# A change to a kernel

A Trainium2 kernel in raw Bass. Each change is traced through the code before it is run; then its result is given, and at the end why.

## The inputs

From the reference program:

~~~python
kernel_name = 'mk_adaln_d1_jaxref_r8_a5ae19'
~~~

The reference program's inputs, by name, type and shape:

~~~text
L0_attn_x: float32 [2, 1024, 128]
L0_attn_in_proj_f: float32 [512, 128]
L0_attn_conv_w_f: float32 [256, 4]
L0_attn_conv_b_f: float32 [256]
L0_attn_x_proj_f: float32 [96, 256]
L0_attn_dt_w_f: float32 [256, 64]
L0_attn_dt_b_f: float32 [256]
L0_attn_A_log_f: float32 [256, 16]
L0_attn_D_f: float32 [256]
L0_attn_out_proj_f: float32 [128, 256]
L0_attn_in_proj_b: float32 [512, 128]
L0_attn_conv_w_b: float32 [256, 4]
L0_attn_conv_b_b: float32 [256]
L0_attn_x_proj_b: float32 [96, 256]
L0_attn_dt_w_b: float32 [256, 64]
L0_attn_dt_b_b: float32 [256]
L0_attn_A_log_b: float32 [256, 16]
L0_attn_D_b: float32 [256]
L0_attn_out_proj_b: float32 [128, 256]
L0_attn_ln_w: float32 [128]
L0_attn_ln_b: float32 [128]
L0_ffn_Wg: float32 [8, 128]
L0_ffn_W1: float32 [8, 128, 512]
L0_ffn_b1: float32 [8, 512]
L0_ffn_W2: float32 [8, 512, 128]
L0_ffn_b2: float32 [8, 128]
L0_c: float32 [2, 128]
L0_wmod: float32 [128, 768]
~~~

## The kernel

This version passes the check below. Parts that the changes do not touch are left out, as marked.

~~~python
import numpy as np
import concourse.bass as bass
from concourse import mybir
from contextlib import ExitStack
NB, L, D = 2, 1024, 128
DI, DS, DC, DR = 256, 16, 4, 64
E, TOPK, F = 8, 64, 512
P = 128
NH = DI // P
NBLK = L // P
CH = 512
NCH = L // CH
BPC = CH // P
XD = DR + 2 * DS
NU = 2 * NB
NG = NU * DS
NT = NG * NH
PAD = DC - 1
FC = F // P
NPAIR = E // 2
EPS = 1e-5
NBIAS = 2 * NH
WPARTS = [("a_log", 2 * NH * DS), ("dskip", 2 * NH),
          ("in_x", 2 * DI), ("in_z", 2 * DI), ("xproj", 2 * NH * XD), ("outproj", 2 * NH * D),
          ("wg", E), ("b1", E * FC), ("b2", E), ("bias", 2 * NBIAS), ("convc", 2 * NH * DC)]
WAT, WCOLS = {}, 0
# ... lines 27 to 29 left out
CONVW_COLS = 2 * DC * DI
FIRST_ITEMS = ([("B", 0), ("B", 1), ("BT", 0)]
               + [("DT", j) for j in range(4)] + [("DV", 0), ("DV", 1), ("DU", 2), ("DU", 3)])
LAST_ITEMS = [("YT", j) for j in range(4)] + [("O", j) for j in range(2)]
NORM_ITEMS = [("LT", 0), ("LT", 1), ("LG", 0), ("ST", 0), ("QT", 0), ("QE", 0), ("CT", 0), ("PS", 0)]
NORM_AT = {8: 0, 9: 1, 11: 2, 12: 3, 13: 4, 14: 5, 15: 6, 30: 7}
POW_AT = (9, 15)
NORM_ITEM_AT = {("LT", 0): 0, ("LT", 1): 1, ("LG", 0): 3, ("ST", 0): 7, ("QT", 0): 15, ("QE", 0): 16, ("CT", 0): 24,
                ("PS", 0): 26}
SOFTMAX_AT = 6
QUARTERS_AT, EXPERTS_AT, CUT_AT = 9, 18, 23
NQ = 4
QL = L // NQ
NR = TOPK // 8
NPICK = 2 * NR - 1
def parts_of(kind):
    return 4 if kind == "X" else 1 if kind in ("QT", "QE", "CT") else 2
def schedule():
    parts = [[] for _ in range(NT)]
    for u in range(NU):
        items = []
        if u + 1 < NU:
            items += [("X", 0, u + 1)]
            items += [(k, j, u - 1) for k, j in LAST_ITEMS] if u > 0 else [("Z", j, u) for j in range(4)]
            items += [("X", j, u + 1) for j in range(1, 4)]
            items += [("B", 0, u + 1), ("B", 1, u + 1), ("BT", 0, u + 1)]
            items += [("DT", j, u + 1) for j in range(4)] + [("Z", j, u + 1) for j in range(4)]
            items += [("DU", j, u + 1) for j in range(4)]
        at = NH * DS * u
        for it in items:
            for p in range(0, parts_of(it[0]), 2):
                parts[at] += [(it, p), (it, p + 1)]
                at += 1
        assert at <= NH * DS * (u + 1) - 2
    at = NH * DS * (NU - 1)
    for (k, j), t in NORM_ITEM_AT.items():
        parts[at + t] += [((k, j, 0), p) for p in range(parts_of(k))]
    for k, j in LAST_ITEMS:
        t = min(t for t in range(3, NH * DS) if not parts[at + t])
        parts[at + t] += [((k, j, NU - 2), 0), ((k, j, NU - 2), 1)]
    ends = [[it for it, p in row if p == parts_of(it[0]) - 1] for row in parts]
    return parts, [row[0] if row else None for row in ends]
PARTS, ENDS = schedule()
SP_AT = 22
GATES_AT, ADD_LN_AT = 9, (11, 13)
ORDER = [(k, j, 0) for k, j in FIRST_ITEMS]
ORDER += [it for it in ENDS if it is not None]
NLAST = len(ORDER)
ORDER += [(k, j, NU - 1) for k, j in LAST_ITEMS] + [(k, j, 1) for k, j in NORM_ITEMS]
NUMBER = {it: n for n, it in enumerate(ORDER)}
NFIRST = len(FIRST_ITEMS)
BY_ACT = ("B", "DT", "DU", "YT", "LT")
BY_DVE = ("DV", "X", "Z", "BT", "O", "LG", "ST", "QT", "QE", "CT", "PS")
def count_of(it, kinds):
    return sum(o[0] in kinds for o in ORDER[:NUMBER[it] + 1])
def product_at(e):
    u, t = divmod(e, DS * NH)
    if u + 1 == NU or t not in (SP_AT + 1, SP_AT + 2):
        return None
    return t - SP_AT - 1
def build_block(nc, x_d, mod_d, wpack_d, bcast_d, dtw_d, w1_d, w2_d, crow_d, out_d):
    fp32 = mybir.dt.float32
    ALU = mybir.AluOpType
    ACT = mybir.ActivationFunctionType
    AX = mybir.AxisListType
    ctx = ExitStack()
    with ctx:
        def sb(name, shape):
            return ctx.enter_context(nc.sbuf_tensor(name, shape, fp32))
        def pb(name, shape):
            return ctx.enter_context(nc.psum_tensor(name, shape, fp32))
        def sem(name):
            return ctx.enter_context(nc.semaphore(name))
# ... lines 103 to 106 left out
        bias3 = ctx.enter_context(nc.sbuf_tensor("bias3", [3, 2, NH, P], mybir.dt.bfloat16))
        ones3 = ctx.enter_context(nc.sbuf_tensor("ones3", [3, 1], mybir.dt.bfloat16))
        part16 = ctx.enter_context(nc.sbuf_tensor("part16", [P, 2, NBIAS], mybir.dt.bfloat16))
# ... lines 110 to 115 left out
        area2 = sb("area2", [P, 2, 2, NBLK, DI])
        duT = [area2[:, p, 0] for p in range(2)]
        gz = [area2[:, p, 1] for p in range(2)]
        bT = sb("bT", [P, 2, NBLK, DS])
        pre = sb("pre", [P, NH, L])
        xdbl = sb("xdbl", [XD, L])
        th = sb("th", [P, CH])
        dA = sb("dA", [P, 3, L])
        dBuT = sb("dBuT", [P, 2, NBLK, DI])
        hc = sb("hc", [P, 3, L])
        area3 = sb("area3", [P, 6 + NH, L])
        hs = area3[:, 0:3, :]
        Cb = area3[:, 3:6, :]
        yg = area3[:, 6:6 + NH, :]
        du = yg
        wtap = sb("wtap", [P, 2, DC, DI])
        Aneg = sb("Aneg", [P, 2, NH, DS])
        dskip = sb("dskip", [P, 2, NH, P])
        ident = sb("ident", [P, P])
        ones = sb("ones", [1, P])
        scT = sb("scT", [P, 4, NB])
        modT = sb("modT", [P, 6, NB])
        g0 = sb("g0", [P, NB, D])
        g1 = sb("g1", [P, NB, D])
        b2g = sb("b2g", [P, NB, E])
        st = sb("st", [P, NB * NBLK, 6])
        mv = sb("mv", [P, NB * NBLK, 2])
        rstd = sb("rstd", [P, NB * NBLK])
        mhalf = sb("mhalf", [P, NB * NBLK])
        upto = ctx.enter_context(nc.sbuf_tensor("upto", [P, P], mybir.dt.bfloat16))
        ones16 = ctx.enter_context(nc.sbuf_tensor("ones16", [P, P], mybir.dt.bfloat16))
        marks = ctx.enter_context(nc.sbuf_tensor("marks", [P, NBLK, 2, E], mybir.dt.bfloat16))
# ... lines 148 to 150 left out
        def bank(it):
            n = NUMBER[it]
            if n >= NLAST:
                return [pro, dBu[1]][(n - NLAST) % 2]
            if n < NFIRST:
                return [pro, yT[:, 0, 0:BPC], yT[:, 0, BPC:NBLK], yT[:, 1, 0:BPC], yT[:, 1, BPC:NBLK]][n % 5]
            return pro
        def flat(b):
            return b[:, :] if len(b.shape) == 2 else b.rearrange("p n t -> p (n t)")
        def wait_x(eng, half, c, u):
            if u == 0:
                eng.wait_ge(x0_ready, half + 1)
            else:
                wait_item(eng, "X", half * NCH + c, u)
# ... lines 165 to 192 left out
        bias_ready = sem("bias_ready")
        gab_kept = sem("gab_kept")
        pro_ready = sem("pro_ready")
        item_act = sem("item_act")
        item_dve = sem("item_dve")
        tanh_ready = sem("tanh_ready")
        delta_ready = sem("delta_ready")
        du_ready = sem("du_ready")
        c_stored = sem("c_stored")
        cb_ready = [sem(f"cb_ready{i}") for i in range(3)]
        da_ready = sem("da_ready")
        dbut_ready = sem("dbut_ready")
        dbu_ready = sem("dbu_ready")
        scan_done = sem("scan_done")
        hc_done = sem("hc_done")
        last_hc = sem("last_hc_done")
        yacc_done = sem("yacc_done")
        gate_done = sem("gate_done")
        act_step = sem("act_step")
        dve_step = sem("dve_step")
        var_ready = sem("var_ready")
        rstd_ready = sem("rstd_ready")
        lnx_ready = sem("lnx_ready")
        exp_ready = sem("exp_ready")
        sm_ready = sem("sm_ready")
# ... lines 218 to 231 left out
        gelu_ready = sem("gelu_ready")
        turned = sem("onehot_turned")
        kept_act = sem("onehot_kept_act")
        kept_dve = sem("onehot_kept_dve")
# ... lines 236 to 241 left out
        s_out = sem("out_stored")
        def w(name, n=None):
            return wp[:, WAT[name]:WAT[name] + (dict(WPARTS)[name] if n is None else n)]
        def down_bank(q):
            return dBu[0] if q % 2 == 0 else dBu[2]
        def up_bank(q):
            return flat(yT[:, 0, q % 2 * BPC:(q % 2 + 1) * BPC])
        def dtb(dr, half):
            at = WAT["bias"] + NBIAS + dr * NH + half
            return wp[:, at:at + 1]
        def unit(u):
            return u // 2, u % 2, u % 2
        def wait_item(eng, *it):
            if it[0] in BY_ACT:
                eng.wait_ge(item_act, count_of(it, BY_ACT))
            else:
                eng.wait_ge(item_dve, count_of(it, BY_DVE))
        def chunks(u):
            return range(NCH) if u % 2 == 0 else range(NCH - 1, -1, -1)
        def wait_delta(eng, half, u):
            if u == 0:
                wait_item(eng, "DT", half * NCH + NCH - 1, 0)
            else:
                eng.wait_ge(delta_ready, NH * (u - 1) + half + 1)
        def xh(half):
            return yT[:, half].rearrange("p n t -> p (n t)")
# ... lines 268 to 322 left out
        def _(sp):
            def load_x(b):
                sp.dma_start(x[:, b], x_d[b].rearrange("(n p) d -> p n d", p=P)).then_inc(s_x[b], 16)
# ... lines 326 to 333 left out
            for g in range(NG):
# ... lines 335 to 341 left out
                if g == NG - DS // 2:
                    wait_item(sp, "X", 3, NU - 1)
                    sp.wait_ge(var_ready, 2)
                    wait_item(sp, "LG", 0, 0)
                    for dst, lo, hi in ((w2a, 0, 4), (w2b, 4, 6), (w2c, 6, 8)):
                        sp.dma_start(dst, w2_d[lo:hi].rearrange("e (c p) h -> p e c h", p=P)).then_inc(s_w2, 16)
                sp.dma_start(Cb[:, g % 3, :], crow_d[u, s:s + 1, :].partition_broadcast(P)).then_inc(cb_ready[g % 3], 16)
            sp.wait_ge(dbu_ready, NCH * NT)
            sp.dma_start(w1s, w1_d.rearrange("e h f -> h e f")).then_inc(s_w1, 16)
            for b in range(NB):
# ... lines 352 to 380 left out
            def pool_du(half, u):
                _, _, par = unit(u)
                wait_delta(g_, half, u)
                for c in range(NCH):
                    wait_item(g_, "X", half * NCH + c, u)
                g_.tensor_tensor(du[:, half, :], delta[par][:, half, :], xc[par][:, half, :],
                                 ALU.mult).then_inc(du_ready, 1)
            pows = [0]
            def rstd_pow(b):
                pows[0] += 1
                g_.wait_ge(var_ready, pows[0])
                rs = slice(b * NBLK, (b + 1) * NBLK)
                g_.tensor_tensor(rstd[:, rs], rstd[:, rs], mhalf[:, rs], ALU.pow).then_inc(rstd_ready, 1)
# ... lines 394 to 414 left out
        def _(act):
            cnt = [0]
            def then_wait(ins):
                cnt[0] += 1
                ins.then_inc(act_step, 1)
                act.wait_ge(act_step, cnt[0])
# ... lines 421 to 427 left out
            def modulate(b):
                act.wait_ge(xn_turned, b + 1)
                for c in range(NCH):
                    src = yT[:, 0, c * BPC:(c + 1) * BPC].rearrange("p n t -> p (n t)") if b == 0 else dBu[1 + c][:, :]
                    last = nc.scalar.activation(hT[:, b, PAD + c * CH:PAD + (c + 1) * CH], src, ACT.Identity,
                                                bias=modT[:, 0, b:b + 1], scale=modT[:, 1, b:b + 1])
                last.then_inc(ht_ready, 1)
            modulate(0)
            def item_a(kind, j, u):
                b, dr, par = unit(u)
                it = (kind, j, u)
                src = flat(bank(it))
                half, c = divmod(j, NCH)
                if kind not in ("DV", "BT", "O", "LG", "ST", "QT", "QE", "CT", "PS"):
                    act.wait_ge(pro_ready, NUMBER[it] + 1)
                if kind in ("X", "Z"):
                    nc.scalar.activation(th[:, :], src, ACT.Tanh).then_inc(tanh_ready, 1)
                elif kind == "B":
                    if u > 0:
                        act.wait_ge(c_stored, 16 * u)
                    nc.scalar.activation(xdbl[:, j * CH:(j + 1) * CH], src[0:XD, :], ACT.Copy).then_inc(item_act, 1)
                elif kind == "DT":
                    dst, func = (delta[par], ACT.Softplus) if u == 0 else (pre, ACT.Identity)
                    nc.scalar.activation(dst[:, half, c * CH:(c + 1) * CH], src, func,
                                         bias=dtb(dr, half)).then_inc(item_act, 1)
                elif kind == "DU":
                    nc.scalar.activation(duT[par][:, c * BPC:(c + 1) * BPC, half * P:(half + 1) * P],
                                         src.rearrange("p (n d) -> p n d", n=BPC), ACT.Copy).then_inc(item_act, 1)
                elif kind == "LT":
                    nc.scalar.activation(lnT[:, u, j * CH:(j + 1) * CH], src, ACT.Identity, bias=modT[:, 3, u:u + 1],
                                         scale=modT[:, 4, u:u + 1]).then_inc(item_act, 1)
                elif kind == "YT":
                    nc.scalar.activation(yg[:, half, c * CH:(c + 1) * CH], src, ACT.Copy).then_inc(item_act, 1)
            def softplus(u):
                _, _, par = unit(u)
                wait_item(act, "DT", NH * NCH - 1, u)
                for half in range(NH):
                    nc.scalar.activation(delta[par][:, half, :], pre[:, half, :], ACT.Softplus).then_inc(delta_ready, 1)
            def exp_tile(e):
                u, s, half = e // (DS * NH), e // NH % DS, e % NH
                _, dr, par = unit(u)
                if s == 0:
                    wait_delta(act, half, u)
                if e >= 3:
                    act.wait_ge(scan_done, NCH * (e - 2))
                nc.scalar.activation(dA[:, e % 3, :], delta[par][:, half, :], ACT.Exp,
                                     scale=Aneg[:, dr, half, s:s + 1]).then_inc(da_ready, 1)
            def scale_block(g, n):
                u, s = divmod(g, DS)
                _, _, par = unit(u)
                return nc.scalar.activation(dBuT[:, g % 2, n, :], duT[par][:, n, :], ACT.Copy,
                                            scale=bT[:, par, n, s:s + 1])
            def scale_blocks(g, i):
                u = g // DS
                c = chunks(u)[i]
                if g % DS == 0 and i == 0:
                    wait_item(act, "DU", 3, u)
                    if u == 0:
                        wait_item(act, "DV", 1, 0)
                    wait_item(act, "BT", 0, u)
                if g >= 2:
                    freed = list(chunks((g - 2) // DS)).index(c)
                    act.wait_ge(dbu_ready, NCH * (NH * (g - 1) - 1) + freed + 1)
                for n in range(c * BPC, (c + 1) * BPC):
                    last = scale_block(g, n)
                last.then_inc(dbut_ready, 1)
            def logits_exp(b):
                wait_item(act, "LG", 0, b)
                rs = slice(b * NBLK, (b + 1) * NBLK)
                nc.scalar.activation(lg[:, rs, :], lg[:, rs, :], ACT.Exp).then_inc(exp_ready, 1)
# ... lines 498 to 507 left out
                act.wait_ge(taps_ready, half + 1)
                nc.scalar.activation(th0[half], xc[0][:, half, :], ACT.Tanh).then_inc(th0_ready, 1)
            nc.scalar.preload_act_table(ACT.Softplus)
            for k, j in FIRST_ITEMS:
                if (k, j) == ("DU", 2):
                    act.wait_ge(others_ready, 1)
                    exp_tile(0)
                item_a(k, j, 0)
            scale_blocks(0, 0)
            scale_blocks(1, 0)
            for e in range(NT):
                g, half = divmod(e, NH)
                if e + 1 < NT:
                    exp_tile(e + 1)
                first = g + 1 < NG and (g + 1) % DS == 0
                if half == 0:
                    if g + 1 < NG:
                        scale_blocks(g + 1, 0 if first else 1)
                else:
                    if first:
                        scale_blocks(g + 1, 1)
                    if g + 2 < NG and (g + 2) % DS != 0:
                        scale_blocks(g + 2, 0)
                if e and ENDS[e - 1] is not None:
                    item_a(*ENDS[e - 1])
                if e % (DS * NH) == SP_AT and g // DS + 1 < NU:
                    softplus(g // DS + 1)
                if e == NH * DS * (NU - 1) + SOFTMAX_AT - 1:
                    logits_exp(0)
            for k, j in LAST_ITEMS:
                item_a(k, j, NU - 1)
            def gathered_tokens(b):
                act.wait_ge(gathered, b + 1)
                nc.scalar.activation(exT[:, b, :], dBu[0][:, :], ACT.Identity,
                                     bias=modT[:, 3, b:b + 1], scale=modT[:, 4, b:b + 1]).then_inc(ext_ready, 1)
            def slots_softmax(b):
                act.wait_ge(slots_shifted, b + 1)
                nc.scalar.activation(slg[:, b], slg[:, b], ACT.Exp).then_inc(slots_exp, 1)
            def keep_turned(b, m):
                q, c = divmod(m, NCH)
                act.wait_ge(turned, b * 2 * NPAIR + m + 1)
                nc.scalar.activation(onehotT[:, b, q, c * BPC:(c + 1) * BPC, :], yT[:, 1, c * BPC:(c + 1) * BPC],
                                     ACT.Copy).then_inc(kept_act, 1)
            def keep_down(b, q):
                act.wait_ge(down_ready, b * NPAIR + q + 1)
                for e in (2 * q, 2 * q + 1):
                    last = nc.scalar.activation(eoT[:, e, :], down_bank(q)[:, e % 2 * TOPK:(e % 2 + 1) * TOPK], ACT.Identity,
                                                bias=b2g[:, b, e:e + 1], scale=modT[:, 5, b:b + 1])
                last.then_inc(eot_ready, 1)
            def hidden(b, q):
                act.wait_ge(up_ready, b * NPAIR + q + 1)
                if q >= 2:
                    act.wait_ge(down_ready, b * NPAIR + q - 1)
                for i in range(2):
                    for c in range(FC):
                        at = (i * FC + c) * TOPK
                        last = nc.scalar.activation(hid[:, q % 2, i, c, :], up_bank(q)[:, at:at + TOPK],
                                                    ACT.Gelu_apprx_tanh, bias=b1c[:, 2 * q + i, c:c + 1])
                last.then_inc(gelu_ready, 1)
            def keep_eo(b, q):
                act.wait_ge(gcol_ready, 1)
                act.wait_ge(eo_turned, b * NPAIR + q + 1)
                nc.scalar.activation(eo[:, b, q, :], down_bank(q)[:, P:2 * P], ACT.Copy,
                                     scale=gcol[:, b, q:q + 1]).then_inc(eo_ready, 1)
# ... lines 572 to 603 left out
        def _(dve):
            cnt = [0]
            def step(ins):
                cnt[0] += 1
                ins.then_inc(dve_step, 1)
                dve.wait_ge(dve_step, cnt[0])
            def x_stats(b):
                rows = range(b * NBLK, (b + 1) * NBLK)
                rs = slice(b * NBLK, (b + 1) * NBLK)
                dve.wait_ge(s_x[b], 16)
                for n in rows:
                    last = nc.vector.bn_stats(st[:, n, :], x[:, b, n % NBLK, :])
                step(last)
                for n in rows:
                    last = nc.vector.bn_aggr(mv[:, n, :], st[:, n, :])
                step(last)
                nc.vector.tensor_scalar(rstd[:, rs], mv[:, rs, 1], EPS, None, ALU.add).then_inc(xvar_ready, 1)
            def x_norm(b):
                dve.wait_ge(xrstd_ready, b + 1)
                for n in range(NBLK):
                    r = b * NBLK + n
                    last = nc.vector.tensor_scalar(acc[:, b, n, :], x[:, b, n, :], mv[:, r, 0:1], rstd[:, r:r + 1],
                                                   ALU.subtract, ALU.mult)
                last.then_inc(xn_ready, 1)
# ... lines 628 to 641 left out
            nc.vector.tensor_scalar(modT[:, 1, :], modT[:, 1, :], 1.0, None, ALU.add)
            nc.vector.tensor_scalar(modT[:, 4, :], modT[:, 4, :], 1.0, None, ALU.add).then_inc(modt_ready, 1)
            nc.vector.tensor_copy(part16[:, 0, :], biasc).then_inc(scaled_ready, 1)
            def first_taps(half):
                dve.wait_ge(acc0_ready, half + 1)
                for k in range(DC - 2, -1, -1):
                    back = DC - 1 - k
                    ins = nc.vector.scalar_tensor_tensor(xc[0][:, half, back:L], xh(half)[:, 0:L - back],
                                                         convc[:, 0, half, k:k + 1], xc[0][:, half, back:L],
                                                         ALU.mult, ALU.add)
                    if k:
                        step(ins)
                    else:
                        ins.then_inc(taps_ready, 1)
            def first_x(half):
                dve.wait_ge(th0_ready, half + 1)
                nc.vector.scalar_tensor_tensor(xc[0][:, half, :], th0[half], 1.0, xc[0][:, half, :],
                                               ALU.add, ALU.mult).then_inc(x0_ready, 1)
            def first_du(half):
                wait_delta(dve, half, 0)
                nc.vector.tensor_tensor(du[:, half, :], delta[0][:, half, :], xc[0][:, half, :],
                                        ALU.mult).then_inc(du_ready, 1)
            def bias_parts():
                dve.wait_ge(scaled_ready, 1)
                step(nc.vector.tensor_copy(part32[:, :, 0], part16[:, 0, :]))
                step(nc.vector.tensor_tensor(part32[:, :, 2], biasc, part32[:, :, 0], ALU.subtract))
                step(nc.vector.tensor_copy(part16[:, 1, :], part32[:, :, 2]))
                step(nc.vector.tensor_copy(part32[:, :, 1], part16[:, 1, :]))
                nc.vector.tensor_tensor(part32[:, :, 2], part32[:, :, 2], part32[:, :, 1],
                                        ALU.subtract).then_inc(parts_ready, 1)
            def keep_gate_rows():
                dve.wait_ge(gab_ready, 1)
                nc.vector.tensor_copy(gtemp[:, 0, :], dBu[0][:, 0:NB * D]).then_inc(gab_kept, 1)
            def first_high_blocks():
                wait_item(dve, "BT", 0, 0)
                wait_item(dve, "DV", 1, 0)
                wait_item(dve, "DU", 3, 0)
                for n in range(NBLK // 2, NBLK):
                    last = nc.vector.tensor_scalar(dBuT[:, 0, n, :], duT[0][:, n, :], bT[:, 0, n, 0:1], None, ALU.mult)
                last.then_inc(high0_ready, 1)
            def tap_weights():
                dve.wait_ge(s_cw, 16)
                for dr in range(2):
                    for k in range(DC):
                        last = nc.vector.scalar_tensor_tensor(wtap[:, dr, k, :], convw[:, dr, k, :], 0.5, inx[:, dr, :],
                                                              ALU.mult, ALU.mult)
                last.then_inc(weights_ready, 1)
            def other_weights():
                nc.vector.tensor_scalar(wz, wz, 0.5, None, ALU.mult)
                dve.wait_ge(aexp_ready, 1)
                nc.vector.tensor_scalar(Aneg[:, :, :, :], Aneg[:, :, :, :], -1.0, None, ALU.mult)
                dve.wait_ge(s_c, 10)
                for dr in range(2):
                    for half in range(NH):
                        at = WAT["dskip"] + dr * NH + half
                        last = nc.vector.tensor_scalar(dskip[:, dr, half, :], ident[:, :], wp[:, at:at + 1], None, ALU.mult)
                last.then_inc(others_ready, 1)
            def clamp_gate(out, g, sign, size):
                step(nc.vector.tensor_scalar(sign, g, 0.0, 2.0, ALU.is_ge, ALU.mult))
                step(nc.vector.scalar_tensor_tensor(size, g, -1.0, g, ALU.mult, ALU.max))
                step(nc.vector.tensor_scalar(size, size, 0.25, None, ALU.max))
                step(nc.vector.scalar_tensor_tensor(out, sign, -1.0, size, ALU.add, ALU.mult))
            def gates():
                dve.wait_ge(gab_kept, 1)
                clamp_gate(gtemp[:, 0, :], gtemp[:, 0, :], gtemp[:, 1, :], gtemp[:, 2, :])
                dve.wait_ge(s_v, 32)
                for b in range(NB):
                    ga = gtemp[:, 0, b * D:(b + 1) * D]
                    nc.vector.tensor_tensor(g1[:, b, :], ga, lnw, ALU.mult)
                    step(nc.vector.tensor_tensor(g0[:, b, :], ga, lnb, ALU.mult))
                clamp_gate(modT[:, 5, :], modT[:, 5, :], scT[:, 0, :], scT[:, 1, :])
                for b in range(NB):
                    nc.vector.tensor_scalar(b2g[:, b, :], w("b2"), modT[:, 5, b:b + 1], None, ALU.mult)
            def add_ln_b(b):
                step(nc.vector.tensor_tensor(x[:, b], x[:, b], g0[:, b:b + 1, :].to_broadcast([P, NBLK, D]), ALU.add))
            def item_v(kind, j, u):
# ... lines 718 to 729 left out
                elif kind == "DV":
                    dve.wait_ge(pro_ready, NUMBER[it] + 1)
                    nc.vector.tensor_copy(duT[par][:, c * BPC:(c + 1) * BPC, half * P:(half + 1) * P],
                                          src.rearrange("p (n d) -> p n d", n=BPC)).then_inc(item_dve, 1)
                elif kind == "BT":
                    dve.wait_ge(pro_ready, NUMBER[it] + 1)
# ... lines 736 to 752 left out
                elif kind == "QE":
# ... lines 754 to 757 left out
                    nc.vector.tensor_tensor(fold.rearrange("p (q k) -> p q k", q=2), lists[:, 0:2, :], others,
                                            ALU.max).then_inc(item_dve, 1)
                    wait_item(dve, *it)
                elif kind == "CT":
# ... lines 762 to 777 left out
                elif kind == "O":
                    dst = acc[:, b, j * BPC:(j + 1) * BPC, :].rearrange("p n d -> p (n d)")
                    dve.wait_ge(pro_ready, NUMBER[it] + 1)
                    if dr == 0:
# ... lines 782 to 784 left out
            def norm_stage(b, stage):
# ... lines 786 to 790 left out
                if stage in (0, 5):
                    for n in rows:
                        last = nc.vector.bn_stats(st[:, n, :], src[:, b, n % NBLK, :])
                    step(last)
                elif stage in (1, 6):
                    for n in rows:
                        last = nc.vector.bn_aggr(mv[:, n, :], st[:, n, :])
                    step(last)
                    nc.vector.tensor_scalar(rstd[:, rs], mv[:, rs, 1], EPS, None, ALU.add).then_inc(var_ready, 1)
                elif stage in (2, 7):
                    dve.wait_ge(rstd_ready, 2 * b + (1 if stage == 2 else 2))
                    if stage == 7 and b == 0:
                        dve.wait_ge(delta_ready, NH * (NU - 1))
                    dst = acc if stage == 2 else lnx
                    for r in rows:
                        last = nc.vector.tensor_scalar(dst[:, b, r % NBLK, :], src[:, b, r % NBLK, :], mv[:, r, 0:1],
                                                       rstd[:, r:r + 1], ALU.subtract, ALU.mult)
                    if stage == 2:
                        step(last)
                    else:
                        last.then_inc(lnx_ready, 1)
                elif stage == 3:
                    step(nc.vector.tensor_tensor(acc[:, b], acc[:, b], g1[:, b:b + 1, :].to_broadcast([P, NBLK, D]),
                                                 ALU.mult))
                elif stage == 4:
                    step(nc.vector.tensor_tensor(x[:, b], x[:, b], acc[:, b], ALU.add))
            def scan_chunk(e, i):
                u, q = e // (DS * NH), NCH * e + i
                c = chunks(u)[i]
                if i == 0:
                    dve.wait_ge(da_ready, e + 1)
                    if e >= 3:
                        dve.wait_ge(hc_done, e - 2)
                dve.wait_ge(dbu_ready, q + 1)
                if i:
                    dve.wait_ge(scan_done, q)
                lo, hi = c * CH, (c + 1) * CH
                if u % 2 == 0:
                    init = hs[:, e % 3, lo - 1:lo] if i else 0.0
                    nc.vector.tensor_tensor_scan(hs[:, e % 3, lo:hi], dA[:, e % 3, lo:hi], dBu[q % 3][:, :],
                                                 init, ALU.mult, ALU.add).then_inc(scan_done, 1)
                else:
                    init = hs[:, e % 3, hi:hi + 1] if i else 0.0
                    nc.vector.tensor_tensor_scan(hs[:, e % 3, lo:hi][:, ::-1], dA[:, e % 3, lo:hi][:, ::-1],
                                                 dBu[q % 3][:, ::-1], init, ALU.mult, ALU.add).then_inc(scan_done, 1)
            def gate(u, half):
                _, _, par = unit(u)
                dve.wait_ge(yacc_done, NH * DS * (u + 1) - (NH - 1 - half))
                wait_item(dve, "Z", 3, u)
                at = gz[par][:, :, half * P:(half + 1) * P]
                nc.vector.tensor_tensor(at, yT[:, half], at, ALU.mult).then_inc(gate_done, 1)
            def softmax(b):
                rs = slice(b * NBLK, (b + 1) * NBLK)
                dve.wait_ge(exp_ready, b + 1)
                step(nc.vector.tensor_reduce(lsum[:, rs], lg[:, rs, :], AX.X, ALU.add))
                step(nc.vector.reciprocal(lsum[:, rs], lsum[:, rs]))
                nc.vector.tensor_tensor(sm[:, b], lg[:, rs, :], lsum[:, rs].unsqueeze(2).to_broadcast([P, NBLK, E]),
                                        ALU.mult).then_inc(sm_ready, 1)
            def pick_quarters(b, k):
                r, marking = divmod(k, 2)
                src = smT if r == 0 else smW
                row = best4[:, 8 * r:8 * r + 8]
                if marking:
                    step(nc.vector.match_replace(smW, row, src, -1.0))
                elif k == NPICK - 1:
                    nc.vector.max(row, src).then_inc(quarters_ready, 1)
                else:
                    step(nc.vector.max(row, src))
            def pick_experts(b, k):
                r, marking = divmod(k, 2)
                src = fold if r == 0 else foldW
                row = best[:, 8 * r:8 * r + 8]
                if marking:
                    step(nc.vector.match_replace(foldW, row, src, -1.0))
                else:
                    step(nc.vector.max(row, src))
            def cut_rows(b):
                last = best[:, TOPK - 1:TOPK]
                nc.vector.tensor_copy(spread[:, 0, :], last.to_broadcast([E, P])).then_inc(cut_ready, 1)
                step(nc.vector.tensor_scalar(same, best, last, None, ALU.is_equal))
                step(nc.vector.tensor_reduce(room, same, AX.X, ALU.add))
                nc.vector.tensor_copy(spread[:, 1, :], room.to_broadcast([E, P])).then_inc(room_ready, 1)
            def build_onehot(b, ns):
                wait_item(dve, "PS", 0, b)
                for n in ns:
                    nc.vector.tensor_tensor(onehot[:, b, n, :].rearrange("p (e k) -> p e k", e=E),
                                            posT[:, b, n, :].unsqueeze(2).to_broadcast([P, E, TOPK]),
                                            iotak[:, :].unsqueeze(1).to_broadcast([P, E, TOPK]),
                                            ALU.is_equal).then_inc(onehot_ready, 1)
            def slots_shift(b):
                slogits = dBu[0][:, 0:NPAIR * E].rearrange("p (q e) -> p q e", e=E)
                dve.wait_ge(slogits_ready, b + 1)
                step(nc.vector.tensor_reduce(smax[:, b], slogits, AX.X, ALU.max))
                nc.vector.tensor_tensor(slg[:, b], slogits, smax[:, b].unsqueeze(2).to_broadcast([P, NPAIR, E]),
                                        ALU.subtract).then_inc(slots_shifted, 1)
            def slots_weights(b):
                dve.wait_ge(slots_exp, b + 1)
                step(nc.vector.tensor_reduce(smax[:, b], slg[:, b], AX.X, ALU.add))
                step(nc.vector.reciprocal(smax[:, b], smax[:, b]))
                step(nc.vector.tensor_tensor(gtmp[:, b], slg[:, b], emask[:, :, :], ALU.mult))
                step(nc.vector.tensor_reduce(gcol[:, b], gtmp[:, b], AX.X, ALU.add))
                ins = nc.vector.tensor_tensor(gcol[:, b], gcol[:, b], smax[:, b], ALU.mult)
                if b == 0:
                    ins.then_inc(gcol_ready, 1)
                else:
                    step(ins)
            def add_experts(b):
                for c in range(NCH):
                    dve.wait_ge(scattered, NCH * b + c + 1)
                    ns = slice(c * BPC, (c + 1) * BPC)
                    nc.vector.tensor_tensor(x[:, b, ns, :], yT[:, 0, ns, :], x[:, b, ns, :], ALU.add).then_inc(x2_ready, 1)
            bias_parts()
# ... lines 903 to 911 left out
            tap_weights()
            item_v("BT", 0, 0)
            for half in range(NH):
                first_du(half)
            item_v("DV", 0, 0)
            item_v("DV", 1, 0)
            first_high_blocks()
            for e in range(NT):
                g, half = divmod(e, NH)
                u, s = divmod(g, DS)
                scan_chunk(e, 0)
                if u > 0 and e % (NH * DS) in (1, 2):
                    gate(u - 1, e % (NH * DS) - 1)
                if e and ENDS[e - 1] is not None:
                    item_v(*ENDS[e - 1])
                scan_chunk(e, 1)
                if e == GATES_AT:
                    gates()
                if e in ADD_LN_AT:
                    add_ln_b(ADD_LN_AT.index(e))
                if e - NH * DS * (NU - 2) in NORM_AT:
                    norm_stage(0, NORM_AT[e - NH * DS * (NU - 2)])
                if u == NU - 1:
                    t = e % (NH * DS)
                    if t == SOFTMAX_AT:
                        softmax(0)
                    elif QUARTERS_AT <= t < QUARTERS_AT + NPICK // 3:
                        for k in range(3 * (t - QUARTERS_AT), 3 * (t - QUARTERS_AT) + 3):
                            pick_quarters(0, k)
# ... lines 941 to 945 left out
            def last_product():
                e = NT - 1
                dve.wait_ge(cb_ready[(NG - 1) % 3], 16 * ((NG - 1) // 3 + 1))
                dve.wait_ge(yacc_done, e - 2)
                dve.wait_ge(scan_done, NCH * NT)
                nc.vector.tensor_tensor(hc[:, e % 3, :], hs[:, e % 3, :], Cb[:, (NG - 1) % 3, :],
                                        ALU.mult).then_inc(last_hc, 1)
            def shifted_norm(b):
                rows = range(b * NBLK, (b + 1) * NBLK)
                for r in rows:
                    last = nc.vector.scalar_tensor_tensor(acc[:, b, r % NBLK, :], acc[:, b, r % NBLK, :], mv[:, r, 0:1],
                                                          g1[:, b, :], ALU.subtract, ALU.mult)
                step(last)
            def add_norm(b):
                rows = range(b * NBLK, (b + 1) * NBLK)
                dve.wait_ge(rstd_ready, 2 * b + 1)
                for r in rows:
                    last = nc.vector.scalar_tensor_tensor(x[:, b, r % NBLK, :], acc[:, b, r % NBLK, :], rstd[:, r:r + 1],
                                                          x[:, b, r % NBLK, :], ALU.mult, ALU.add)
                step(last)
# ... lines 966 to 996 left out
            def keep_down(b, q):
                dve.wait_ge(down_ready, b * NPAIR + q + 1)
                for e in (2 * q, 2 * q + 1):
                    last = nc.vector.tensor_scalar(eoT[:, e, :], down_bank(q)[:, e % 2 * TOPK:(e % 2 + 1) * TOPK], modT[:, 5, b:b + 1],
                                                   b2g[:, b, e:e + 1], ALU.mult, ALU.add)
                last.then_inc(eot_ready, 1)
            def keep_eo(b, q):
                dve.wait_ge(eo_turned, b * NPAIR + q + 1)
                nc.vector.tensor_scalar(eo[:, b, q, :], down_bank(q)[:, P:2 * P], gcol[:, b, q:q + 1], None,
                                        ALU.mult).then_inc(eo_ready, 1)
            for q in range(NPAIR):
                dve.wait_ge(turned, 2 * NPAIR + 2 * q + 2)
                nc.vector.tensor_copy(onehotT[:, 1, q, BPC:NBLK, :], yT[:, 1, BPC:NBLK]).then_inc(kept_dve, 1)
                if q:
                    keep_down(1, q - 1)
# ... lines 1012 to 1018 left out
        def _(pe):
            def mm(out, lhsT, rhs, start, stop):
                return nc.tensor.matmul(out, lhsT, rhs, start=start, stop=stop, skip_group_check=True)
            def turn(out, in_, start, idn=None):
                return nc.tensor.matmul(out, in_, ident[:, :] if idn is None else idn, start=start, stop=True,
                                        is_transpose=True, skip_group_check=True)
# ... lines 1025 to 1029 left out
            def turn_xn(b):
                pe.wait_ge(xn_ready, b + 1)
                for n in range(NBLK):
                    dst = yT[:, 0, n, :] if b == 0 else dBu[1 + n // BPC][:, n % BPC * P:(n % BPC + 1) * P]
                    last = turn(dst, acc[:, b, n, :], True)
                last.then_inc(xn_turned, 1)
# ... lines 1036 to 1046 left out
            def turn_parts():
                pe.wait_ge(parts_ready, 1)
                pe.wait_ge(modt_ready, 1)
                for k in range(NBIAS):
                    last = turn(pro[0:3, k * P:(k + 1) * P], part32[:, k, :], True)
                last.then_inc(parts_turned, 1)
            def item_t(it, part):
# ... lines 1054 to 1139 left out
                elif kind == "O":
                    if part == 0:
                        wait_item(pe, "YT", 3, u)
                    for i in (2 * part, 2 * part + 1):
                        n = j * BPC + i
                        o = dst[:, i * D:(i + 1) * D]
                        if dr == 0:
                            turn(o, hT[:, b, PAD + n * P:PAD + (n + 1) * P], True)
                        for h in range(NH):
                            last = mm(o, yg[:, h, n * P:(n + 1) * P], outproj[:, dr, h, :],
                                      dr == 1 and h == 0, h == NH - 1)
                if part == parts_of(kind) - 1:
                    last.then_inc(pro_ready, 1)
            def dbu_chunk(e, i):
                u, half = e // (DS * NH), e % NH
                g, q = e // NH, NCH * e + i
                c = chunks(u)[i]
                if e == 0 and i == 1:
                    pe.wait_ge(high0_ready, 1)
                elif half == 0:
                    pe.wait_ge(dbut_ready, max(NCH * g - 1, 0) + i + 1)
                if q >= 3:
                    pe.wait_ge(scan_done, q - 2)
                for k in range(BPC):
                    last = turn(dBu[q % 3][:, k * P:(k + 1) * P],
                                dBuT[:, g % 2, c * BPC + k, half * P:(half + 1) * P], True)
                last.then_inc(dbu_ready, 1)
            def y_start(u, half):
                _, dr, par = unit(u)
                if u > 0:
                    pe.wait_ge(gate_done, NH * (u - 1) + half + 1)
                for n in range(NBLK):
                    mm(yT[:, half, n, :], xc[par][:, half, n * P:(n + 1) * P], dskip[:, dr, half, :],
                       n % BPC == 0, True)
            def y_add(e):
                half = e % NH
                if e == NT - 1:
                    pe.wait_ge(last_hc, 1)
                else:
                    pe.wait_ge(hc_done, e + 1)
                for n in range(NBLK):
                    last = turn(yT[:, half, n, :], hc[:, e % 3, n * P:(n + 1) * P], False)
                last.then_inc(yacc_done, 1)
# ... lines 1183 to 1188 left out
            for k, j in FIRST_ITEMS[NCH:]:
                if (k, j) == ("DT", 0):
                    pe.wait_ge(s_v, 32)
                for part in range(parts_of(k)):
# ... lines 1193 to 1210 left out
            def gather(b, ns):
                for n in ns:
                    pe.wait_ge(onehot_ready, b * NBLK + n + 1)
                    last = mm(dBu[0][:, :], lnx[:, b, n, :], onehot[:, b, n, :], n == 0, n == NBLK - 1)
                if n == NBLK - 1:
                    last.then_inc(gathered, 1)
            def slot_logits(b):
                pe.wait_ge(ext_ready, b + 1)
                for q in range(NPAIR):
                    last = mm(dBu[0][:, q * E:(q + 1) * E], exT[:, b, q * P:(q + 1) * P], w("wg"), True, True)
                last.then_inc(slogits_ready, 1)
            def up(b, q):
                if q >= 2:
                    pe.wait_ge(gelu_ready, b * NPAIR + q - 1)
                for i in range(2):
                    for c in range(FC):
                        at = (i * FC + c) * TOPK
                        e = 2 * q + i
                        last = mm(up_bank(q)[:, at:at + TOPK], w1s[:, e, c * P:(c + 1) * P],
                                  exT[:, b, e * TOPK:(e + 1) * TOPK], True, True)
                last.then_inc(up_ready, 1)
            def down(b, q):
                pe.wait_ge(gelu_ready, b * NPAIR + q + 1)
                if q == 0:
                    pe.wait_ge(slots_shifted, b + 1)
                if q >= 2:
                    pe.wait_ge(eo_ready, b * NPAIR + q - 1)
                for i in range(2):
                    e = 2 * q + i
                    for c in range(FC):
                        last = mm(down_bank(q)[:, e % 2 * TOPK:(e % 2 + 1) * TOPK], w2s[e][:, c, :], hid[:, q % 2, i, c, :],
                                  c == 0, c == FC - 1)
                last.then_inc(down_ready, 1)
            def turn_onehot(b, m):
                q, c = divmod(m, NCH)
                if b == 0 and m >= 2:
                    pe.wait_ge(kept_act, m - 1)
                elif b == 1 and m < 2:
                    pe.wait_ge(kept_act, 2 * NPAIR)
                elif b == 1:
                    pe.wait_ge(kept_dve if c else kept_act, (0 if c else 2 * NPAIR) + m // 2)
                for n in range(c * BPC, (c + 1) * BPC):
                    last = turn(yT[:, 1, n, :], onehot[:, b, n, q * P:(q + 1) * P], True)
                last.then_inc(turned, 1)
            def turn_eo(b, q):
                pe.wait_ge(eot_ready, b * NPAIR + q + 1)
                last = turn(down_bank(q)[:, P:2 * P], eoT[:, 2 * q:2 * q + 2, :].rearrange("p e k -> p (e k)"), True)
                last.then_inc(eo_turned, 1)
            def experts(b):
                pe.wait_ge(x2_ready, 2)
                for q in range(NPAIR):
                    up(b, q)
                    turn_onehot(b, 2 * q)
                    turn_onehot(b, 2 * q + 1)
                    if q:
                        down(b, q - 1)
                    if q >= 2:
                        turn_eo(b, q - 2)
            def norm_items(items):
                for k, j in items:
                    for part in range(parts_of(k)):
                        item_t((k, j, 1), part)
# ... lines 1273 to 1334 left out
def kernel(**inputs):
# ... lines 1336 to 1338 left out
    def both(name, lay):
        return [lay(a[f"L0_attn_{name}_{d}"]) for d in "fb"]
    def halves(m):
        return m.reshape(NH, P, -1).transpose(1, 0, 2).reshape(P, -1)
# ... lines 1343 to 1355 left out
    aps = [nc.dram_tensor(k, v.shape, mybir.dt.from_np(v.dtype), kind="ExternalInput").ap() for k, v in arrays.items()]
    crow = nc.dram_tensor("c_rows", (NU, DS, L), mybir.dt.float32, kind="Internal").ap()
    out = nc.dram_tensor("out", (NB, L, D), mybir.dt.float32, kind="ExternalOutput").ap()
# ... lines 1359 to 1362 left out
~~~

## The check

Each version is built for the chip and then run in the instruction-level simulator with its race detector on. The run must end, and the outputs must be finite and agree with the reference within bounds. A version can fail by a data race, a semaphore race, a deadlock, NaN or inf, wrong values, a read of memory that it has not written, or a refusal by the build. The simulator fills memory that was never written with NaN and refuses most reads of bytes that still belong to an earlier tile.

## Change 1, to the kernel above

~~~diff
--- before.py
+++ after.py
@@ -45,22 +45,34 @@
 def parts_of(kind):
     return 4 if kind == "X" else 1 if kind in ("QT", "QE", "CT") else 2
 def schedule():
-    parts = [[] for _ in range(NT)]
+    parts, softplus_at = [[] for _ in range(NT)], [0] * (NU - 1)
     for u in range(NU):
         items = []
         if u + 1 < NU:
-            items += [("X", 0, u + 1)]
-            items += [(k, j, u - 1) for k, j in LAST_ITEMS] if u > 0 else [("Z", j, u) for j in range(4)]
-            items += [("X", j, u + 1) for j in range(1, 4)]
-            items += [("B", 0, u + 1), ("B", 1, u + 1), ("BT", 0, u + 1)]
-            items += [("DT", j, u + 1) for j in range(4)] + [("Z", j, u + 1) for j in range(4)]
-            items += [("DU", j, u + 1) for j in range(4)]
+            turned = [(k, j, u - 1) for k, j in LAST_ITEMS[0:4]]
+            added = [(k, j, u - 1) for k, j in LAST_ITEMS[4:6]]
+            early = [("X", 0, u + 1)]
+            z = [("Z", j, u + 1) for j in range(4)]
+            x = [("X", j, u + 1) for j in range(1, 4)]
+            steps = [("B", 0, u + 1), ("B", 1, u + 1), ("BT", 0, u + 1)] + [("DT", j, u + 1) for j in range(4)]
+            turns = [("DU", j, u + 1) for j in range(4)]
+            if u == 0:
+                items = early + [("Z", j, 0) for j in range(4)] + x + steps + [None, None] + z + turns
+            elif u + 2 < NU:
+                items = early + turned + x + steps + added + z + turns
+            else:
+                items = early + turned + added + z[0:2] + x + steps + [None, None] + turns + z[2:4]
         at = NH * DS * u
         for it in items:
+            if it is None:
+                at += 1
+                continue
+            if it[0] == "DT":
+                softplus_at[u] = at - NH * DS * u + 1
             for p in range(0, parts_of(it[0]), 2):
                 parts[at] += [(it, p), (it, p + 1)]
                 at += 1
-        assert at <= NH * DS * (u + 1) - 2
+        assert at <= NH * DS * (u + 1) - 1
     at = NH * DS * (NU - 1)
     for (k, j), t in NORM_ITEM_AT.items():
         parts[at + t] += [((k, j, 0), p) for p in range(parts_of(k))]
@@ -68,9 +80,12 @@
         t = min(t for t in range(3, NH * DS) if not parts[at + t])
         parts[at + t] += [((k, j, NU - 2), 0), ((k, j, NU - 2), 1)]
     ends = [[it for it, p in row if p == parts_of(it[0]) - 1] for row in parts]
-    return parts, [row[0] if row else None for row in ends]
-PARTS, ENDS = schedule()
-SP_AT = 22
+    return parts, [row[0] if row else None for row in ends], softplus_at
+PARTS, ENDS, SP_AT = schedule()
+BY_VECTOR = []
+for _u in range(NU - 1):
+    for _e in range(NH * DS * _u + SP_AT[_u], NH * DS * _u + SP_AT[_u] + 3):
+        BY_VECTOR.append((_e // NH + 2, 0) if _e % NH else (_e // NH + 1, 1))
 GATES_AT, ADD_LN_AT = 9, (11, 13)
 ORDER = [(k, j, 0) for k, j in FIRST_ITEMS]
 ORDER += [it for it in ENDS if it is not None]
@@ -82,11 +97,13 @@
 BY_DVE = ("DV", "X", "Z", "BT", "O", "LG", "ST", "QT", "QE", "CT", "PS")
 def count_of(it, kinds):
     return sum(o[0] in kinds for o in ORDER[:NUMBER[it] + 1])
+def by_scalar(g, i):
+    return NCH * g + i + 1 - sum(c <= (g, i) for c in [(0, 1)] + BY_VECTOR)
 def product_at(e):
     u, t = divmod(e, DS * NH)
-    if u + 1 == NU or t not in (SP_AT + 1, SP_AT + 2):
+    if u + 1 == NU or t - SP_AT[u] not in (1, 2):
         return None
-    return t - SP_AT - 1
+    return t - SP_AT[u] - 1
 def build_block(nc, x_d, mod_d, wpack_d, bcast_d, dtw_d, w1_d, w2_d, crow_d, out_d):
     fp32 = mybir.dt.float32
     ALU = mybir.AluOpType
@@ -127,7 +144,7 @@
         hs = area3[:, 0:3, :]
         Cb = area3[:, 3:6, :]
         yg = area3[:, 6:6 + NH, :]
-        du = yg
+        du = pre
         wtap = sb("wtap", [P, 2, DC, DI])
         Aneg = sb("Aneg", [P, 2, NH, DS])
         dskip = sb("dskip", [P, 2, NH, P])
@@ -202,6 +219,7 @@
         cb_ready = [sem(f"cb_ready{i}") for i in range(3)]
         da_ready = sem("da_ready")
         dbut_ready = sem("dbut_ready")
+        vector_scaled = sem("blocks_scaled_by_vector")
         dbu_ready = sem("dbu_ready")
         scan_done = sem("scan_done")
         hc_done = sem("hc_done")
@@ -517,21 +535,25 @@
             scale_blocks(1, 0)
             for e in range(NT):
                 g, half = divmod(e, NH)
-                if e + 1 < NT:
+                u, t = divmod(e, DS * NH)
+                ahead = u + 1 < NU and t == SP_AT[u]
+                if e + 1 < NT and not (u + 1 < NU and t == SP_AT[u] + 1):
                     exp_tile(e + 1)
+                if ahead:
+                    exp_tile(e + 2)
                 first = g + 1 < NG and (g + 1) % DS == 0
                 if half == 0:
-                    if g + 1 < NG:
+                    if g + 1 < NG and (g + 1, 1) not in BY_VECTOR:
                         scale_blocks(g + 1, 0 if first else 1)
                 else:
                     if first:
                         scale_blocks(g + 1, 1)
-                    if g + 2 < NG and (g + 2) % DS != 0:
+                    if g + 2 < NG and (g + 2) % DS != 0 and (g + 2, 0) not in BY_VECTOR:
                         scale_blocks(g + 2, 0)
                 if e and ENDS[e - 1] is not None:
                     item_a(*ENDS[e - 1])
-                if e % (DS * NH) == SP_AT and g // DS + 1 < NU:
-                    softplus(g // DS + 1)
+                if ahead:
+                    softplus(u + 1)
                 if e == NH * DS * (NU - 1) + SOFTMAX_AT - 1:
                     logits_exp(0)
             for k, j in LAST_ITEMS:
@@ -679,6 +701,16 @@
                 for n in range(NBLK // 2, NBLK):
                     last = nc.vector.tensor_scalar(dBuT[:, 0, n, :], duT[0][:, n, :], bT[:, 0, n, 0:1], None, ALU.mult)
                 last.then_inc(high0_ready, 1)
+            def scale_four(g, i):
+                u, s = divmod(g, DS)
+                _, _, par = unit(u)
+                c = chunks(u)[i]
+                freed = list(chunks((g - 2) // DS)).index(c)
+                dve.wait_ge(dbu_ready, NCH * (NH * (g - 1) - 1) + freed + 1)
+                for n in range(c * BPC, (c + 1) * BPC):
+                    last = nc.vector.tensor_scalar(dBuT[:, g % 2, n, :], duT[par][:, n, :], bT[:, par, n, s:s + 1],
+                                                   None, ALU.mult)
+                last.then_inc(vector_scaled, 1)
             def tap_weights():
                 dve.wait_ge(s_cw, 16)
                 for dr in range(2):
@@ -800,7 +832,7 @@
                 elif stage in (2, 7):
                     dve.wait_ge(rstd_ready, 2 * b + (1 if stage == 2 else 2))
                     if stage == 7 and b == 0:
-                        dve.wait_ge(delta_ready, NH * (NU - 1))
+                        wait_item(dve, "DU", 3, NU - 1)
                     dst = acc if stage == 2 else lnx
                     for r in rows:
                         last = nc.vector.tensor_scalar(dst[:, b, r % NBLK, :], src[:, b, r % NBLK, :], mv[:, r, 0:1],
@@ -925,6 +957,8 @@
                 if e and ENDS[e - 1] is not None:
                     item_v(*ENDS[e - 1])
                 scan_chunk(e, 1)
+                if u + 1 < NU and 0 <= e % (DS * NH) - SP_AT[u] < 3:
+                    scale_four(*BY_VECTOR[3 * u + e % (DS * NH) - SP_AT[u]])
                 if e == GATES_AT:
                     gates()
                 if e in ADD_LN_AT:
@@ -1157,7 +1191,10 @@
                 if e == 0 and i == 1:
                     pe.wait_ge(high0_ready, 1)
                 elif half == 0:
-                    pe.wait_ge(dbut_ready, max(NCH * g - 1, 0) + i + 1)
+                    if (g, i) in BY_VECTOR:
+                        pe.wait_ge(vector_scaled, BY_VECTOR.index((g, i)) + 1)
+                    else:
+                        pe.wait_ge(dbut_ready, by_scalar(g, i))
                 if q >= 3:
                     pe.wait_ge(scan_done, q - 2)
                 for k in range(BPC):
~~~

### Trace

1. Hunks in order.
- `schedule()` reorders the items, adds None gaps, loosens the assert and returns `softplus_at`.
- `SP_AT` becomes a list, and `BY_VECTOR` lists (g, i) pairs.
- `by_scalar` is added and `product_at` is rewritten.
- `du` moves from `yg` to `pre`.
- The semaphore `vector_scaled` is new.
- The scalar loop issues one exp early, skips some blocks and moves softplus.
- `scale_four` is added on DVE and called after `scan_chunk(e, 1)`.
- Stage 7 waits on a DU item.
- `dbu_chunk` waits on one of two semaphores.

2. Slots. NH*DS is 32; an X takes two slots and every other item here takes one.
- u=0: X0 0-1, Z 2-5, X 6-11, B/BT 12-14, DT 15-18, gap 19-20, Z 21-24, DU 25-28.
- u=1: X0 0-1, YT 2-5, X 6-11, B/BT 12-14, DT 15-18, O 19-20, Z 21-24, DU 25-28.
- u=2: X0 0-1, YT 2-5, O 6-7, Z0-1 8-9, X 10-15, B/BT 16-18, DT 19-22, gap 23-24, DU 25-28, Z2-3 29-30.
- `at` ends at 29, 29 and 31, within the new bound 31. u=3 has no items, so the assert sees 0.
- `SP_AT` is [19, 19, 23]; with the unit base, e = 19, 51 and 87, all odd.

3. `BY_VECTOR`. Odd e gives (e//2+2, 0), even e gives (e//2+1, 1). The lists are (11,0),(11,1),(12,0); (27,0),(27,1),(28,0); (45,0),(45,1),(46,0). None crosses a unit edge (g = 16, 32, 48). ACT would have issued (11,0) at e=19, (11,1) at e=20 and (12,0) at e=21. The two `not in BY_VECTOR` tests drop exactly these.

4. Do the scalar counts still match? ACT increments in (g, i) order, including the boundary e=30 (16,0), then e=31 (16,1),(17,0). `by_scalar(0,0)` = 1 and `by_scalar(1,0)` = 2+0+1-1 = 2, equal to the old formula. `by_scalar(12,1)` = 24+1+1-4 = 22: 26 pairs through (12,1) minus (0,1) and three by DVE. After all nine, (63,1) gives 128-10 = 118, and ACT issues 118. `vector_scaled` rises in list order, so `index + 1` names the right block. Each semaphore has one incrementing engine.

5. Can `scale_four` overwrite `dBuT` still being read? For (11,0) the wait is `dbu_ready` >= 2*(2*10-1)+0+1 = 39, which is tile 19 chunk 0, second half of g=9. (11,1) needs 40, (12,0) needs 43 (tile 21 chunk 0). Unit 1 runs chunks reversed, but g and g-2 share the unit, so `freed` equals i. DVE has already scanned those tiles, so the waits pass at once and close the hazard. ACT's next write of the slot, for g+2, waits for `dbu_ready` from PE, which itself waited for `vector_scaled`.

6. Are `duT` and `bT` visible to DVE? In unit 0 `first_high_blocks` waits for BT, DV and DU. Later, ACT passes `wait_item(act, "DU", 3, u)` and `"BT"` before its first block; `dbut_ready` leads to PE, and PE's `dbu_ready` leads to DVE. The later overwrite of `duT[par]` follows `vector_scaled`, PE and `pro_ready`. The operands are fp32 in SBUF with a [P, 1] scalar, the form already in `first_high_blocks`; the Trainium skill lists a per-partition scalar operand for the Vector engine.

7. Deadlock through the delegated blocks? PE needs (11,0) for tile 22, q=44, where it also needs scan 42, that is tile 20 done. DVE issues (11,0) at the end of step 19 and (11,1) at the end of step 20, neither dependent on tile 22. (12,0) is needed only at tile 24. No cycle.

8. The early exp. At e=19 ACT issues exp 20, then exp 21, then skips at e=20 and resumes with exp 22 at e=21. exp 21 waits `scan_done` >= 38, tiles 0-18 done, and its slot 21%3 = 0 was tile 18's. Does tile 18 need anything ACT does later in step 19? DVE step 18 handles `ENDS[17]`, whose ACT half is in ACT step 18; blocks (9,0) and (9,1) were issued at e=15 and 16. Nothing points forward. At e=87 the same holds for tile 86 and g=43.

9. Softplus timing. DT3 ends at slot 18, so ACT consumes it at e=19 just before `softplus`; at u=2 slot 22 is consumed at e=87. `product_at` then gives Pool half 0 and 1 at t = 20, 21 (24, 25 in u=2). DU0 is at slot 25 and DU2 at 27, so the PE steps lie later than the Pool steps.

10. `du` in `pre`. Pool writes `pre[half]` after `wait_delta`, and `delta_ready` is incremented by the softplus that read that half. PE's DU turns read it; the next unit's DT writes `pre` on ACT only after `pro_ready` counted past those DUs. In unit 0 softplus goes straight to `delta`, so `first_du` finds no DT data there. Could an early buffer live in `pre`? `gtemp`, `convw` and `th0` are named in left-out lines. `tap_weights` precedes `first_du` on DVE, but the place of `gtemp`, read at e=9, is not shown. This stays open.

11. Later tenant of `pre`. Stage 7 for b=0 writes `lnx`, and its old wait on softplus suggests that it overlays `pre`. The new wait is `wait_item(dve, "DU", 3, NU - 1)`, an ACT increment after PE finished the last DU. DU3 ends at e=92, ACT serves it at e=93, DVE waits at e=94. No DVE work after that point is needed for it.

12. Moved items.
- O of unit 0 now reads `yg` at 51-52; `du` no longer writes there, and YT of unit 1 comes at 66-69.
- O of unit 1 ends at slot 7 and is served at e=72 before `norm_stage(0, 0)` in the same step.
- Z0-1 of unit 3 overwrite `gz[1]` after YT of unit 1, with `pro_ready` in order.
- Z3 at 94 is served at e=95; the w2 loads also wait for LG of b=0, which is numbered after it.

13. The item bodies, the Pool loop and some PE waits are partly left out; any use of `SP_AT` there cannot be seen.

14. Weighing. The printed counts, slots and waits agree in each unit. The riskiest new access is Pool's write of `du` into `pre`, closed by `wait_delta(g_, half, u)` against softplus and by the DU wait in stage 7 against `lnx`. The residual risk is an unseen early alias of `pre`, which would show as wrong values or a race. The forecast is a pass.

Verdict before the run: it passes the check (chance of passing: 77 in 100).

### Result

The version passed the check. It also gave the right result on a Trainium2 chip.

## Why change 1 passed

A near version failed with a data race:

~~~text
RaceCondition: Single-core race (core 0)
WRITE(area3) without proper synchronization with prior op READ(area3) which is PE instruction #1046, but this WRITE is only synchronized with PE instructions through #1036.
Prior Instruction I-4963 :  PE Matmult out=[dt.float32@pro_set:[[512, 128], [1, 128]]] in=[dt.float32@wp_set+1476:[[2060, 128], [1, 128]], dt.float32@area3_set+6144:[[8192, 128], [1, 128]]] start_tensor_calc=False stop_tensor_calc=False tile_size=(128, 128) tile_position=(0, 0) 
[cut]
~~~

From that version to this one:

~~~diff
--- before.py
+++ after.py
@@ -145,5 +145,5 @@
         Cb = area3[:, 3:6, :]
         yg = area3[:, 6:6 + NH, :]
-        du = yg
+        du = pre
         wtap = sb("wtap", [P, 2, DC, DI])
         Aneg = sb("Aneg", [P, 2, NH, DS])
@@ -833,5 +833,5 @@
                     dve.wait_ge(rstd_ready, 2 * b + (1 if stage == 2 else 2))
                     if stage == 7 and b == 0:
-                        dve.wait_ge(delta_ready, NH * (NU - 1))
+                        wait_item(dve, "DU", 3, NU - 1)
                     dst = acc if stage == 2 else lnx
                     for r in rows:
~~~

The new `schedule()` puts the O items of unit 0 (`added`) after the DT items of unit 2, at slots 51-52. Those O matmuls read `yg`, planes 6 and 7 of `area3`. With `du = yg`, Pool's product for unit 2 writes the same planes after `wait_delta`, and that wait covers only the DT items and softplus, not the later O reads.

This is what the near version's message shows. The prior PE matmul reads `area3_set+6144`, plane 6 (6*1024), against `wp_set`, with start False, which fits an O matmul of a forward unit. The writer is not named; it is likely Pool's `tensor_tensor` into `du`. In the kernel before the change O stood ahead of DT, so PE order, `pro_ready` and softplus covered it.

`du = pre` removes the shared bytes. In `pre` the write is safe: `delta_ready` comes from the softplus that read that half, and the next DT write waits for a `pro_ready` count past the DU reads. The DU wait in stage 7 covers PE's new reads of `pre` before `lnx` is written, if `lnx` overlays it, as the old wait suggests; that wait alone was not run. The rule comes from the code and the message.

The trace in hindsight. The forecast was right. Step 12 decided it: unit 0's O reads `yg` at 51-52 and "`du` no longer writes there"; steps 10 and 11 close the new home, `pre`. The slots, the `BY_VECTOR` pairs, the counts 22 and 118 and the waits 39, 40 and 43 recount correctly. Step 10's doubt about an early buffer in `pre` is settled for the simulator by its pass, and the chip run gave the right result. Step 9 rests on loop positions, since the DU item's wait is in the left-out `item_t`; step 11 infers the overlay of `lnx` on `pre`.

To carry over. When a schedule change moves the readers of a buffer past the event that releases another writer of the same bytes, check that the writer's wait still covers those readers; if the writer moves to another buffer, recheck that buffer's next tenant.
